# A change to a kernel

A Trainium2 kernel in raw Bass. Each change is traced through the code before it is run; then its result is given, and at the end why.

## The inputs

From the reference program:

~~~python
kernel_name = 'mk_adj_preln_d2_adj_64_622b4e'
~~~

The reference program's inputs, by name, type and shape:

~~~text
x: float32 [3327, 64]
adj: float32 [3327, 3327]
L0_gnn_weight: float32 [64, 64]
L0_gnn_bias: float32 [64]
L1_gnn_W: float32 [64, 64]
L1_gnn_Theta: float32 [64, 64]
L1_gnn_Wq: float32 [64, 64]
L1_gnn_bq: float32 [64]
L1_gnn_Wv: float32 [64, 64]
L1_gnn_bv: float32 [64]
~~~

## The kernel

This version passes the check below. Parts that the changes do not touch are left out, as marked.

~~~python
import concourse.bass as bass
from concourse import mybir
from contextlib import ExitStack
def bass_adj_preln_gnn_hypergraph(
    nc: bass.Bass,
    x: bass.AP,
    adj: bass.AP,
    l0_weight: bass.AP,
    l0_bias: bass.AP,
    W: bass.AP,
    Theta: bass.AP,
    Wq: bass.AP,
# ... lines 13 to 16 left out
):
# ... lines 18 to 21 left out
    U8 = mybir.dt.uint8
# ... lines 23 to 26 left out
    AX = mybir.AxisListType.X
    RMAX = bass.bass_isa.ReduceOp.max
    RADD = bass.bass_isa.ReduceOp.add
    N, D = x.shape
    P = 128
    B = (N + P - 1) // P
    NP = B * P
    LAST = N - (B - 1) * P
    PADCOLS = NP - N
    assert PADCOLS == 1 and B % 2 == 0
# ... lines 37 to 47 left out
    W_BIAS = MAX_NEIGH * STEP - OWN
    SUP_SCALE = 2.0 ** (127 - MAX_NEIGH)
    SG = 7
    NSG = B // SG
    TAIL = B - NSG * SG
    CHUNKS = [1] * 4 + [2] * ((B - 4) // 2)
    NCH = len(CHUNKS)
    RING = 5
    ROUND = NCH // RING
    assert NCH == ROUND * RING
    CHUNK_AT = [sum(CHUNKS[:c]) for c in range(NCH)]
# ... lines 59 to 64 stand in the diff
    HRS = 2 * RS
    HROUNDS = B // HRS
    assert B == HRS * HROUNDS + 2
    HB = B // 2
    EW = 2 * D + 1
    CW = NP // 8
    PW = 2 * CW
    PAIRS = NP // PW
    TILES_AT = [0, 2, 4, 7]
    SCORES_AT = [0, 2, 6, 2]
    SCORES_WAIT = [1, 4, 3, PAIRS + 2]
    GROUPS = (B + 3) // 4
# ... lines 77 to 86 left out
    SPLIT_HALF = ((0, HB), (HB, B))
# ... lines 88 to 90 left out
    with ctx:
# ... lines 92 to 95 left out
        H = sb("H", [P, B, NP], U8)
        X = sb("X", [P, B, D], F32)
        FEAT = sb("FEAT", [P, B, D], F32)
        PARTS = sb("PARTS", [P, B, 3 * D], BF16)
        XTb = sb("XTb", [P, NP], F32)
        ATT1 = sb("ATT1", [P, NP], F32)
        ARENA = sb("ARENA", [P, 16384], F32)
        XT = XTb[0:D, :]
        XT1 = XTb[0:D + 1, :]
        TMP1 = ATT1[:, 0:B * D].rearrange("p (b d) -> p b d", b=B)
        TMP2 = ATT1[:, B * D:2 * B * D].rearrange("p (b d) -> p b d", b=B)
        at = [0]
        def carve(words, dt=F32):
            a = ARENA[:, at[0]:at[0] + words]
            at[0] += words
            return a if dt == F32 else a.bitcast(dt)
        FST = carve(RING * SG * 2 * P).rearrange("p (r b c) -> p r b c", r=RING, b=SG)
        HS = carve(SG * NP // 4, U8).rearrange("p (b c) -> p b c", b=SG)
        assert at[0] <= 16384
        HTILE = (SG + 1) // 2 * P
        HTR = XTb[:, 0:2 * HTILE].bitcast(BF16).rearrange("p (h k c) -> p h k c", h=2, k=2)
        WTR = XTb[:, 2 * HTILE:4 * HTILE].bitcast(I16).rearrange("p (h k c) -> p h k c", h=2, k=2)
        SUM0 = XTb[:, 4 * HTILE:4 * HTILE + SG * D].rearrange("p (b d) -> p b d", b=SG)
        SUM1 = XTb[:, 4 * HTILE + SG * D:4 * HTILE + 2 * SG * D].rearrange("p (b d) -> p b d", b=SG)
        at[0] = 0
        QA = carve(NP // 2, FP16)
        E11 = carve(NP // 2, FP16)
        E22 = carve(NP // 2, FP16)
        ATT0 = carve(NP)
        XW = carve(B * D).rearrange("p (b d) -> p b d", b=B)
# ... lines 126 to 131 stand in the diff
        DUP = ATT1[:, :].rearrange("p (b d) -> p b d", b=B)
        SQUARES = ATT0[:, 0:B * D].rearrange("p (b d) -> p b d", b=B)
        XN = ATT0[:, B * D:2 * B * D].rearrange("p (b d) -> p b d", b=B)
# ... lines 135 to 140 stand in the diff
        fold = sb("fold", [P, P], F32)
        ones = sb("ones", [P, 1], F32)
        identF = sb("identF", [P, P], F32)
        half_ident = sb("half_ident", [P, P], BF16)
        ident = sb("ident", [P, P], BF16)
        mask_ident = sb("mask_ident", [P, P], BF16)
        count_first = sb("count_first", [P, P], BF16)
        count_next = sb("count_next", [P, P], BF16)
        zeros = sb("zeros", [P, 512], BF16)
        valid = sb("valid", [P, B], F32)
        far = sb("far", [P, B], F32)
# ... lines 152 to 166 left out
        MX = sb("MX", [P, 2, PAIRS + 1], F32)
        NEGM = sb("NEGM", [P, 2], F32)
        ZROW = sb("ZROW", [P, 2], F32)
        RZ = sb("RZ", [P, 2], F32)
# ... lines 171 to 176 left out
        PS = ctx.enter_context(nc.psum_tensor("PS", [P, 8, 512], F32))
        att_dram = nc.dram_tensor("att_row", [NP], F32)
        att_rows = att_dram[:].rearrange("(k q c) -> q k c", k=2, q=4)
        att_back = att_dram[:].rearrange("(b p) -> b p", p=P)
        hp_dram = nc.dram_tensor("h_pruned", [B, P, NP], U8)
# ... lines 182 to 186 left out
        vec_step = sem("vec_step")
# ... lines 188 to 197 left out
        q_evac = sem("q_evac")
# ... lines 199 to 234 left out
        tiles_loaded = [sem(f"tiles_loaded{k}") for k in range(4)]
# ... lines 236 to 245 left out
        s_masked = sem("s_masked")
        max_ready = sem("max_ready")
        z_ready = sem("z_ready")
        rz_ready = sem("rz_ready")
        col_done = sem("col_done")
# ... lines 251 to 269 left out
        held = {e: sem("held_" + e) for e in ("pe", "act", "dve", "pool", "sp")}
        block = ctx.enter_context(nc.Block())
        def hold(eng, name, s, value):
            eng.wait_ge(s, value)
            eng.sem_inc(held[name])
        def all_tiles(eng, body, size=RS):
            with eng.Fori(0, B // size) as n:
                for v in range(size):
                    body(n, n * size + v, v)
            for v in range(2):
                body(B // size, B // size * size + v, v)
        def all_tiles_ahead(eng, first, second):
            first(0, 0, 0)
            with eng.Fori(0, ROUNDS) as n:
                for v in range(RS):
                    first(n + (v + 1) // RS, n * RS + (v + 1), (v + 1) % RS)
                    second(n * RS + v, v)
            first(ROUNDS, B - 1, 1)
# ... lines 288 to 294 stand in the diff
        @block.sync
        def _(sp):
            sp.dma_start(X[:, 0:B - 1, :],
                         x[0:(B - 1) * P, :].rearrange("(b p) d -> p b d", p=P)).then_inc(x_loaded, 16)
            sp.wait_ge(pads_zeroed, 1)
            sp.dma_start(X[0:LAST, B - 1, :], x[(B - 1) * P:N, :]).then_inc(x_loaded, 16)
            def cols(c):
                first = B - CHUNK_AT[c] - CHUNKS[c]
                lo = first * P
                return lo, min(N, lo + CHUNKS[c] * P) - lo
            with sp.Fori(0, NSG) as sg:
                for c in range(NCH):
                    lo, w = cols(c)
                    hold(sp, "sp", cast_done, sg * NCH + (c + 1))
                    sp.dma_start(FST[:, c % RING, :, 0:w],
                                 adj[bass.ds(sg * (SG * P), SG * P), lo:lo + w]
                                 .rearrange("(b p) c -> p b c", p=P)).then_inc(adj_loaded[c % RING], 16)
            for c in range(NCH):
                lo, w = cols(c)
                r0 = NSG * SG * P
                sp.wait_ge(cast_done, NSG * NCH + c + 1)
                sp.dma_start(FST[:, c % RING, 0:TAIL - 1, 0:w],
# ... lines 317 to 319 left out
                sp.dma_start(FST[0:112, c % RING, TAIL - 1, 0:w], adj[r0:r0 + 112, lo:lo + w]).then_inc(adj_loaded[c % RING], 16)
                sp.dma_start(FST[112:LAST, c % RING, TAIL - 1, 0:w], adj[r0 + 112:N, lo:lo + w]).then_inc(adj_loaded[c % RING], 16)
            def load_pairs(source, used, base, per_tile=1):
                def load(n, i, k):
                    hold(sp, "sp", used, n * (RS * per_tile) + (base + (2 * k + 2) * per_tile))
                    sp.dma_start(HST[:, 2 * k:2 * k + 2, :], source(i)).then_inc(tiles_loaded[k], 16)
                with sp.Fori(0, ROUNDS) as n:
                    for k in range(2):
                        load(n, n * RS + 2 * k, k)
                load(ROUNDS, ROUNDS * RS, 0)
            def load_halves(hf, base):
                def load(i, k):
                    sp.dma_start(HSTH[:, 2 * k:2 * k + 2, :],
                                 hp_dram[bass.ds(i, 2), :, hf * HALF:(hf + 1) * HALF]
                                 .rearrange("b p c -> p b c")).then_inc(tiles_loaded[k], 16)
                for k in range(4):
                    load(2 * k, k)
                with sp.Fori(0, HROUNDS - 1) as n:
                    for k in range(4):
                        hold(sp, "sp", g_used, n * HRS + (base + 2 * k + 2))
                        load(n * HRS + (HRS + 2 * k), k)
                hold(sp, "sp", g_used, base + HRS * (HROUNDS - 1) + 2)
                load(B - 2, 0)
            def resident(i):
                return H[:, bass.ds(i, 2), :]
            def pruned(i):
                return hp_dram[bass.ds(i, 2), :, :].rearrange("b p c -> p b c")
            for L in range(LAYERS):
                if L == 0:
                    sp.wait_ge(kept, NCH + (NSG + 1) * NCH)
# ... lines 350 to 356 stand in the diff
                def store_pruned(n, i, v):
                    for u in range(2):
                        hold(sp, "sp", hp_ready, n * RS + (B * L + v + u + 3))
                        sp.dma_start(hp_dram[bass.ds(i + u, 1), :, :].rearrange("o p c -> p (o c)"),
                                     HPST[:, u, :]).then_inc(hp_stored[u], 16)
                sp.wait_ge(max_ready, RS + B * (L + 1))
                cos_load(0, 0, 0)
                cos_load(0, 2, 1)
                sp.wait_ge(rows_ready, L + 1)
                sp.dma_start(att_rows, ROWS[0:97:32, :, :]).then_inc(rows_stored, 16)
                sp.wait_ge(rows_stored, 16 * (L + 1))
                sp.dma_start(ATR[:, :], att_back).then_inc(rows_back, 16)
                with sp.Fori(0, ROUNDS - 1) as n:
# ... lines 370 to 372 left out
                cos_load(ROUNDS, B - 2, 0)
                for k in range(3):
                    store_pruned(ROUNDS - 1, B - 6 + 2 * k, 2 * k)
                sp.wait_ge(g_ready, RS + B * (L + 1))
                for u in range(2):
                    sp.wait_ge(hp_stored[u], 16 + 16 * HB * (L + 1))
                for hf in range(2):
                    if hf:
                        sp.wait_ge(g_used, RS + B * (2 * L + 1))
                    load_halves(hf, RS + B * (2 * L + hf))
                sp.wait_ge(g_used, RS + 2 * B * (L + 1))
                load_pairs(pruned, m_psum, B * L * PAIRS, per_tile=PAIRS)
            sp.wait_ge(feat_ready, 4 + LAYERS)
            sp.dma_start(out[0:(B - 1) * P, :].rearrange("(b p) d -> p b d", p=P), X[:, 0:B - 1, :]).then_inc(out_stored, 16)
            sp.dma_start(out[(B - 1) * P:N, :], X[0:LAST, B - 1, :]).then_inc(out_stored, 16)
            sp.wait_ge(out_stored, 32)
        @block.gpsimd
        def _(pool):
            step = [0]
            def link(ins):
                step[0] += 1
                ins.then_inc(constants_ready, 1)
                pool.wait_ge(constants_ready, step[0])
            pool.sem_inc(cast_done, RING)
            pool.sem_inc(kept, NCH)
            pool.sem_inc(g_ready, RS)
            nc.gpsimd.memset(X[:, B - 1, :], 0.0).then_inc(pads_zeroed, 1)
# ... lines 400 to 405 stand in the diff
            link(nc.gpsimd.memset(eps[:, 1:2], 0.0))
            link(nc.gpsimd.memset(eps[:, 2:3], W_BIAS))
            link(nc.gpsimd.memset(valid[:, :], 1.0))
            link(nc.gpsimd.affine_select(out=valid[:, :], in_=valid[:, :], compare_op=ALU.is_gt, fill=0.0, base=N,
                                         pattern=[[-P, B]], channel_multiplier=-1))
            link(nc.gpsimd.tensor_scalar(cast_by[:, :], valid[:, B - 1:B], H_BYTE, 0.0, ALU.mult, ALU.add))
            link(nc.gpsimd.tensor_scalar(far[:, :], valid[:, :], FAR, -FAR, ALU.mult, ALU.add))
            for m, rest, diag in ((identF, 0.0, 1.0), (ident, 0.0, 1.0), (half_ident, 0.0, 1.0 / H_FP8),
                                  (mask_ident, 0.0, MASK_OFF)):
                link(nc.gpsimd.memset(m[:, :], rest))
# ... lines 416 to 427 left out
            assert step[0] == CONSTANTS
            def cast(sg, c, nb):
                n = sg * NCH + (c + 1)
                lo = (B - CHUNK_AT[c] - CHUNKS[c]) * P
                w = min(N, lo + CHUNKS[c] * P) - lo
# ... lines 433 to 437 left out
                hold(pool, "pool", cols_used, n)
# ... lines 439 to 446 left out
            with pool.Fori(0, NSG) as sg:
# ... lines 448 to 451 left out
            def rows(used, ready, base, in_between=None):
                def one(n, i, v):
                    hold(pool, "pool", used, n * RS + (base + v + 1))
# ... lines 455 to 458 left out
                if in_between is None:
                    all_tiles(pool, one)
                    return
                with pool.Fori(0, ROUNDS - 2) as n:
# ... lines 463 to 465 left out
                for i in range((ROUNDS - 2) * RS, B):
# ... lines 467 to 470 left out
            sums = [0]
            def reduce_at(src, dst, op):
                sums[0] += 1
                across(sums[0], src, dst, op)
            for L in range(LAYERS):
                pool.wait_ge(feat_ready, 4 + L)
                if L == 0:
                    pool.wait_ge(l0_sum, NSG + 1)
                nc.gpsimd.memset(XTb[D:D + 1, :], 1.0).then_inc(ones_row, 1)
                reduce_at(SV[:, 0:1], SV[:, 0:1], RMAX)
                pool.wait_ge(parts_ready, 3 * L + 1)
                def in_between():
                    reduce_at(SQ[:, 0:1], SQ[:, 0:1], RMAX)
                    reduce_at(ST[:, 0:1], ST[:, 0:1], RMAX)
                rows(e_used, e_row_ready, B * L, in_between)
                def other(n, i, v):
                    pool.wait_ge(tiles_loaded[v // 2], loaded_at(L, 1, n, v // 2))
# ... lines 488 to 494 stand in the diff
                reduce_at(G1[:, 2:3], G1[:, 3:4], RADD)
                with pool.Fori(0, ROUNDS) as n:
                    for v in range(RS):
                        other(n + (v + 2) // RS, n * RS + (v + 2), (v + 2) % RS)
                reduce_at(G1[:, 4:5], G1[:, 5:6], RMAX)
                reduce_at(G1[:, 6:7], G1[:, 7:8], RADD)
                pool.wait_ge(parts_ready, 3 * L + 2)
                for hf in range(2):
                    rows(g_used, g_row_ready, B * (2 * L + hf))
        @block.scalar
        def _(act):
            act.sem_inc(deg_rows, 1)
            act.sem_inc(exp_done, 2)
            act.sem_inc(m_act, 2)
# ... lines 509 to 535 left out
            act.wait_ge(constants_ready, CONSTANTS)
            asked(STD[:, :], VAR[:, :], ACT.Sqrt, scale=1.0 / D, bias=eps[:, 0:1])
# ... lines 538 to 550 left out
            def exponents(sg, nb):
                for s in range(B):
                    for h in range(2):
                        w = halves(nb)[h][1] * P
                        act.wait_ge(acc_done, sg * B + (s + 1))
                        hold(act, "act", count_ready, sg * (2 * B) + (2 * s + h + 3))
                        nc.scalar.activation(WTR[:, h, s % 2, 0:w], PS[:, 2 + h, 0:w], ACT.Relu,
                                             bias=eps[:, 2:3]).then_inc(w_ready, 1)
                hold(act, "act", count_ready, sg * (2 * B) + (2 * B + 2))
                for h in range(2):
                    w = halves(nb)[h][1] * P
                    hold(act, "act", deg_psum, sg + 1)
                    last = nc.scalar.activation(ATT1[32 * h:32 * h + 1, bass.ds(sg * (halves(SG)[h][1] * P), w)], PS[32 * h:32 * h + 1, 2 + h, 0:w], ACT.Copy)
                last.then_inc(deg_rows, 1)
            with act.Fori(0, NSG) as sg:
                exponents(sg, SG)
            exponents(NSG, TAIL)
            for L in range(LAYERS):
                if L == 0:
                    squared_features(SQUARES, XN)
                    asked(STD[:, :], VAR[:, :], ACT.Sqrt, scale=1.0 / D, bias=eps[:, 0:1])
# ... lines 572 to 585 left out
                act.wait_ge(scale_ready, 3 * L + 2)
                nc.scalar.activation(QA, ATT1[:, :], ACT.Copy, scale=SQ[:, 2:3]).then_inc(q_high, 1)
                act.wait_ge(half_done, 3 * L + 1)
                for g in range(1, GROUPS, 2):
                    w = len(group(g)) * P
                    nc.scalar.activation(ATT0[:, 4 * P * g:4 * P * g + w], PS[:, g, 0:w],
                                         ACT.Copy).then_inc(et_evac_act, 1)
                for g in range(GROUPS):
                    w = len(group(g)) * P
                    act.wait_ge(fold_psum, GROUPS * L + g + 1)
                    nc.scalar.activation(E11[:, 4 * P * g:4 * P * g + w], PS[:, g, 0:w], ACT.Copy,
# ... lines 597 to 607 stand in the diff
                for g in range(GROUPS):
                    lo, hi = 4 * g, 4 * g + len(group(g))
                    act.wait_ge(dup_first, GROUPS * L + g + 1)
                    nc.scalar.activation(DUP[:, lo:hi, D:2 * D], DUP[:, lo:hi, 0:D], ACT.Copy).then_inc(dup_ready, 1)
                for g in range(GROUPS):
                    w = len(group(g)) * P
                    act.wait_ge(dup_psum, GROUPS * L + g + 1)
                    nc.scalar.activation(C11[:, 4 * P * g:4 * P * g + w], PS[:, g, 0:w], ACT.Copy, scale=COS_SCALE)
                    nc.scalar.activation(CA[0:D, 4 * P * g:4 * P * g + w], PS[0:D, g, 0:w], ACT.Copy,
                                         scale=COS_SCALE).then_inc(c_high, 1)
                act.wait_ge(off_ready, L + 1)
                def cos_exp(n, i, v):
                    u = v % 2
                    act.wait_ge(hp_ready, n * RS + (B * L + v + 1))
                    for q in range(2):
                        hold(act, "act", cos_psum, n * (2 * RS) + (2 * (B * L + v) + q + 1 + 2 * RS))
                        nc.scalar.activation(ATT[u][:, q * HALF:(q + 1) * HALF].rearrange("p (k c) -> p k c", k=4),
                                             PS[:, 4 * q:4 * q + 4, 0:CW], ACT.Exp, scale=1.0 / COS_UNIT,
                                             accum_out=ZC[:, u, q:q + 1]).then_inc(exp_done, 1)
                    hold(act, "act", exp_done, n * (2 * RS) + (2 * (B * L + v) + 4))
                    nc.scalar.activation(ZS[:, u, :], ZC[:, u, :], ACT.Identity, scale=TH[L], bias=OFF[:, bass.ds(i, 1)],
                                         accum_out=THR[:, u:u + 1]).then_inc(thr_done, 1)
                all_tiles(act, cos_exp)
                asked(EXPN[:, :], IMP[:, :], ACT.Exp, bias=G1[:, 5:6], accum_out=G1[:, 6:7])
# ... lines 632 to 639 left out
                def tile_out(n, i, v):
                    u = v % 2
                    act.wait_ge(msg_done, n * RS + (B * L + v + 1))
                    for g in (1, 3):
                        w = min(8 * P, NP - 8 * P * g)
                        hold(act, "act", m_psum, n * (RS * PAIRS) + ((B * L + v + RS) * PAIRS + g + 1))
# ... lines 646 to 648 left out
                all_tiles(act, tile_out)
                features_out()
        @block.vector
        def _(dve):
            chain = [0]
            def link(ins):
                chain[0] += 1
                ins.then_inc(vec_step, 1)
                dve.wait_ge(vec_step, chain[0])
            asks, sums, squares, xts, prods = [0], [0], [0], [0], [0]
# ... lines 659 to 662 left out
            def across(ins):
                sums[0] += 1
                ins.then_inc(node_to_pool, 1)
                dve.wait_ge(node_from_pool, sums[0])
            def per_node(v):
                return v[:, :].unsqueeze(2).to_broadcast([P, B, D])
            def layernorm_relu(squares_at, centred_at, meanwhile=None):
                link(nc.vector.tensor_reduce(MEAN[:, :], X[:, :, :], AX, ALU.add))
# ... lines 671 to 674 left out
                for k, (lo, hi) in enumerate(SPLIT):
                    squares[0] += 1
                    dve.wait_ge(squared, squares[0])
                    last = nc.vector.tensor_reduce(VAR[:, lo:hi], squares_at[:, lo:hi, :], AX, ALU.add)
# ... lines 679 to 709 left out
            dve.sem_inc(cos_psum, 2 * RS)
            dve.sem_inc(ht_ready, 2)
            dve.sem_inc(acc_free, 1)
            dve.sem_inc(s_masked, PAIRS)
            dve.sem_inc(max_ready, RS)
            dve.sem_inc(hp_ready, 2)
            dve.sem_inc(conn_done, 1)
            dve.sem_inc(hp_stored[0], 16)
            dve.sem_inc(hp_stored[1], 16)
            dve.sem_inc(m_vec, 2)
            dve.sem_inc(msg_taken, 1)
            dve.wait_ge(x_loaded, 32)
            layernorm_relu(TMP2, TMP1)
            dve.wait_ge(constants_ready, CONSTANTS)
# ... lines 724 to 740 left out
            def copies(sg, s, nb):
                for h in range(2):
# ... lines 743 to 745 left out
                    hold(dve, "dve", ht_psum, n)
                    nc.vector.tensor_copy(HTR[:, h, s % 2, 0:w], PS[:, h, 0:w]).then_inc(ht_ready, 1)
            def steps(sg, nb):
                for s in range(3, B):
                    copies(sg, s, nb)
                    for c in range(NCH):
# ... lines 752 to 755 left out
                        hold(dve, "dve", cast_done, sg * NCH + (c + 1 + RING))
                        nc.vector.tensor_copy(H[:, bass.ds(sg * SG, nb), lo:hi].bitcast(I32),
                                              HS[:, 0:nb, lo:hi].bitcast(I32)).then_inc(kept, 1)
            def sums_out(sg, nb):
                hold(dve, "dve", acc_done, sg * B + (B + 2))
                for k in range((nb + 1) // 2):
                    m = min(2, nb - 2 * k)
                    last = nc.vector.tensor_reduce(
                        SUM0[:, 2 * k:2 * k + m, :],
                        PS[:, 4 + k, 0:m * 3 * D].rearrange("p (b t d) -> p b d t", b=m, t=3), AX, ALU.add)
                last.then_inc(acc_free, 1)
            def add_to_x(sg, nb):
                hold(dve, "dve", acc_free, sg + 2)
                nc.vector.tensor_tensor(SUM1[:, 0:nb, :], SUM0[:, 0:nb, :],
                                        b0[:, :].unsqueeze(1).to_broadcast([P, nb, D]), ALU.add).then_inc(l0_biased, 1)
                hold(dve, "dve", l0_biased, sg + 1)
                rows = X[:, bass.ds(sg * SG, nb), :]
                nc.vector.tensor_tensor(rows, rows, SUM1[:, 0:nb, :], ALU.add).then_inc(l0_sum, 1)
# ... lines 774 to 776 left out
            with dve.Fori(0, NSG) as sg:
# ... lines 778 to 787 left out
            for L in range(LAYERS):
                if L == 0:
                    def degrees():
                        dve.wait_ge(deg_psum, NSG + 3)
                        for h, (b, nb) in enumerate(halves(SG)):
# ... lines 793 to 796 left out
                            first, rest = halves(TAIL)[h]
                            link(nc.vector.tensor_scalar(DEG[:, NSG * SG + first:NSG * SG + first + rest],
# ... lines 799 to 807 left out
                scaled(SV, nc.vector.tensor_reduce(SV[:, 0:1], LARGEST[:, 0:GROUPS], AX, ALU.max))
# ... lines 809 to 817 left out
                link(nc.vector.tensor_reduce(T_A[:, :], SQUARES, AX, ALU.add))
                ask(nc.vector.tensor_scalar(T_A[:, :], T_A[:, :], NORM_MIN, None, ALU.max))
                link(nc.vector.tensor_reduce(ST[:, 1:2], XW, mybir.AxisListType.XY, ALU.max, apply_absolute_value=True))
                for g in range(GROUPS):
                    w = len(group(g)) * P
                    dve.wait_ge(q_psum, GROUPS * L + g + 1)
                    link(nc.vector.tensor_reduce(LARGEST[:, g:g + 1], PS[:, 7, 0:w], AX, ALU.max,
                                                 apply_absolute_value=True))
                    nc.vector.tensor_copy(ATT1[:, 4 * P * g:4 * P * g + w], PS[:, 7, 0:w]).then_inc(q_evac, 1)
                dve.wait_ge(q_evac, GROUPS * (L + 1))
                scaled(SQ, nc.vector.tensor_reduce(SQ[:, 0:1], LARGEST[:, 0:GROUPS], AX, ALU.max))
                scaled(ST, nc.vector.tensor_copy(ST[:, 0:1], ST[:, 1:2]))
                dve.wait_ge(q_high, L + 1)
                link(nc.vector.scalar_tensor_tensor(QA[D:2 * D, :], ATT1[D:2 * D, :], SQ[D:2 * D, 2:3], QA[D:2 * D, :],
# ... lines 832 to 834 left out
                                             ALU.mult))
                dve.wait_ge(half_done, 3 * L + 1)
                for g in range(0, GROUPS, 2):
                    w = len(group(g)) * P
                    nc.vector.tensor_copy(ATT0[:, 4 * P * g:4 * P * g + w], PS[:, g, 0:w]).then_inc(et_evac, 1)
                for g in range(GROUPS):
                    w = len(group(g)) * P
                    c = slice(4 * P * g, 4 * P * g + w)
                    dve.wait_ge(e_high, GROUPS * L + g + 1)
                    last = nc.vector.scalar_tensor_tensor(E22[:, c], PS[:, g, 0:w], E_SCALE, E11[:, c],
# ... lines 845 to 852 stand in the diff
                        link(nc.vector.reciprocal(RZT[:, :], ZROW[:, u:u + 1]))
                        nc.vector.tensor_scalar(RZ[:, u:u + 1], RZT[:, :], valid[:, B - 1:B], None,
                                                ALU.mult).then_inc(rz_ready, 1)
# ... lines 856 to 862 stand in the diff
                    for q in range(PAIRS):
                        if q % 2 == 0:
                            dve.wait_ge(col_done, t * 2 + (q // 2 + 1))
                        hold(dve, "dve", s_psum, t * PAIRS + (q + 1))
                        for k, w in ((slice(0, 2), CW),) if q < PAIRS - 1 else ((slice(0, 1), CW), (slice(1, 2), CW - 1)):
                            nk = k.stop - k.start
# ... lines 869 to 891 stand in the diff
                ask(nc.vector.tensor_scalar(T_A[:, :], T_A[:, :], NORM_MIN, None, ALU.max))
                link(nc.vector.tensor_scalar(T_B[:, :], FMAG[:, :], 1e-8, None, ALU.max))
                link(nc.vector.reciprocal(T_B[:, :], T_B[:, :]))
                link(nc.vector.tensor_tensor(XN, FEAT[:, :, :], per_node(T_B), ALU.mult))
                dve.wait_ge(rows_psum, L + 1)
                link(nc.vector.tensor_scalar(T_A[:, :], PS[:, 6, 0:B], 0.5, None, ALU.mult))
                link(nc.vector.tensor_scalar(IMP[:, :], STR[:, :], 0.5, None, ALU.mult))
                link(nc.vector.tensor_tensor(IMP[:, :], IMP[:, :], T_A[:, :], ALU.add))
                def node_softmax(g, dst):
                    link(nc.vector.tensor_tensor(IMP[:, :], IMP[:, :], valid[:, :], ALU.mult))
                    link(nc.vector.tensor_tensor(IMP[:, :], IMP[:, :], far[:, :], ALU.add))
                    across(nc.vector.tensor_reduce(G1[:, g:g + 1], IMP[:, :], AX, ALU.max))
# ... lines 904 to 925 left out
                link(nc.vector.tensor_scalar(OFF[:, :], DEG[:, :], -0.5 * TH[L], 0.5 * TH[L] * N, ALU.mult, ALU.add))
                link(nc.vector.tensor_scalar(T_A[:, :], COMP[:, :], -FAR, FAR, ALU.mult, ALU.add))
                nc.vector.tensor_tensor(OFF[:, :], OFF[:, :], T_A[:, :], ALU.add).then_inc(off_ready, 1)
# ... lines 929 to 931 left out
                def prune(n, i, v):
# ... lines 933 to 935 left out
                    if v == 0:
                        dve.wait_ge(conn_done, n + ((ROUNDS + 1) * L + 1))
                    hold(dve, "dve", thr_done, t + 1)
                    nc.vector.tensor_scalar(HPST[:, u, :].bitcast(FP8), ATT[u], THR[:, u:u + 1], None,
                                            ALU.is_ge, ALU.add, accum_out=CN[:, v:v + 1],
                                            saturate=False).then_inc(hp_ready, 1)
                    if v == RS - 1 or (isinstance(i, int) and i == B - 1):
                        hold(dve, "dve", hp_ready, t + 3)
                        nc.vector.tensor_copy(CONN[:, bass.ds(i - v, v + 1)], CN[:, 0:v + 1]).then_inc(conn_done, 1)
                all_tiles(dve, prune)
                dve.wait_ge(conn_done, 1 + (ROUNDS + 1) * (L + 1))
# ... lines 947 to 964 left out
                for hf, (lo, hi) in enumerate(SPLIT_HALF):
                    dve.wait_ge(half_done, 3 * L + hf + 2)
                    for bank in range((HB + 2) // 3):
                        nb = min(3, HB - 3 * bank)
# ... lines 969 to 971 left out
                        last = nc.vector.tensor_reduce(TMP1[:, b:b + nb, :],
                                                       src[:, :, 0:2 * D].rearrange("p b (t d) -> p b d t", t=2), AX, ALU.add)
# ... lines 974 to 984 left out
                def tile_out(n, i, v):
# ... lines 986 to 988 left out
                    for g in (0, 2):
                        hold(dve, "dve", m_psum, t * PAIRS + (g + 1 + RS * PAIRS))
                        nc.vector.tensor_copy(HPT[u][:, 8 * P * g:8 * P * (g + 1)],
                                              PS[:, TILES_AT[g]:TILES_AT[g] + 2, :].rearrange("p k c -> p (k c)")).then_inc(m_vec, 1)
                def message(i, v):
                    hold(dve, "dve", msg_done, i + (B * L + 3))
                    nc.vector.tensor_reduce(FEAT[:, bass.ds(i, 1), :],
                                            PS[:, 6, 0:2 * D].rearrange("p (o t d) -> p o d t", o=1, t=2),
                                            AX, ALU.add).then_inc(msg_taken, 1)
# ... lines 998 to 1001 left out
                    nc.vector.scalar_tensor_tensor(FEAT[:, lo:hi, :],
                                                   PS[:, g, 0:(hi - lo) * D].rearrange("p (b d) -> p b d", d=D), 0.0,
                                                   per_node(DV)[:, lo:hi, :], ALU.max, ALU.mult).then_inc(prod_evac, 1)
                dve.wait_ge(prod_evac, GROUPS * (L + 1))
                if L < LAYERS - 1:
                    dve.sem_inc(feat_ready)
            nc.vector.tensor_tensor(X[:, :, :], X[:, :, :], FEAT[:, :, :], ALU.add).then_inc(feat_ready, 1)
        @block.tensor
        def _(pe):
            pe.sem_inc(cols_used, NCH)
# ... lines 1012 to 1018 stand in the diff
            xts = [0]
            def features(ready):
                for g in range(GROUPS):
                    ready(g)
                    for k, b in enumerate(group(g)):
                        last = nc.tensor.transpose(PS[0:D, g, k * P:(k + 1) * P], FEAT[:, b, :], identF[:, :])
                    last.then_inc(xt_psum, 1)
            def normalised(n):
                def ready(g):
                    for k, (lo, hi) in enumerate(SPLIT):
# ... lines 1029 to 1045 left out
            def add(o, lhsT, rhs):
                return nc.tensor.matmul(o, lhsT, rhs, start=False, stop=True, skip_group_check=True)
            pe.wait_ge(constants_ready, CONSTANTS)
# ... lines 1049 to 1052 left out
            def l0_group(sg, nb):
                def accumulate(s, inc_cols):
                    jb = B - 1 - s
                    pe.wait_ge(w_ready, sg * (2 * B) + (2 * s + 2))
                    for b in range(nb):
# ... lines 1058 to 1060 left out
                        last = add(PS[:, 4 + b // 2, o:o + 3 * D],
# ... lines 1062 to 1065 left out
                def transpose(s, h):
# ... lines 1067 to 1070 left out
                    hold(pe, "pe", ht_ready, sg * (2 * B) + (2 * s + h + 1))
# ... lines 1072 to 1077 left out
                def count(s, h):
# ... lines 1079 to 1085 left out
                    else:
                        pe.wait_ge(w_ready, sg * (2 * B) + (2 * s + h - 1))
                        add(PS[:, 2 + h, 0:w], count_next[:, :], HTR[:, h, (s - 1) % 2, 0:w])
                        last = add(PS[:, 2 + h, 0:w], count_first[:, :], tile)
# ... lines 1090 to 1105 left out
                for h in range(2):
                    w = halves(nb)[h][1] * P
                    last = add(PS[:, 2 + h, 0:w], count_next[:, :], HTR[:, h, (B - 1) % 2, 0:w])
                last.then_inc(deg_psum, 1)
            with pe.Fori(0, NSG) as sg:
# ... lines 1111 to 1121 left out
            for h in range(2):
                for j in range(NSG * halves(SG)[h][1] + halves(TAIL)[h][1]):
                    last = nc.tensor.matmul(PS[:, 7 - h, j:j + 1], ATT1[32 * h:32 * h + 1, j * P:(j + 1) * P],
                                            ones[32 * h:32 * h + 1, :], start=True, stop=True)
                last.then_inc(deg_psum, 1)
            for L in range(LAYERS):
# ... lines 1128 to 1133 left out
                for i in range(B):
                    pe.wait_ge(e_row_ready, B * L + i + 1)
                    for g in range(GROUPS):
                        w = len(group(g)) * P
                        last = add(PS[:, g, 0:w], PROW[:, i % RS, 0:2 * D],
                                   H[:, i, 4 * P * g:4 * P * g + w].bitcast(FP8))
                    last.then_inc(e_used, 1)
                    if i % 2 == 0 and i // 2 < GROUPS:
                        g = i // 2
                        w = len(group(g)) * P
                        if L or g:
                            pe.wait_ge(q_evac, GROUPS * L + g)
                        nc.tensor.matmul(PS[:, 7, 0:w], wqq[:, :], XT1[:, 4 * P * g:4 * P * g + w],
                                         start=True, stop=True).then_inc(q_psum, 1)
                pe.wait_ge(q_evac, GROUPS * (L + 1))
                zero_bank(7, P).then_inc(half_done, 1)
                for g in range(GROUPS):
                    w = len(group(g)) * P
                    if g % 2 == 0:
                        pe.wait_ge(et_evac, (GROUPS + 1) // 2 * L + g // 2 + 1)
                    else:
                        pe.wait_ge(et_evac_act, GROUPS // 2 * L + g // 2 + 1)
                    nc.tensor.matmul(PS[:, g, 0:w], fold[:, :], ATT0[:, 4 * P * g:4 * P * g + w],
                                     start=True, stop=True).then_inc(fold_psum, 1)
                def scores(i, q):
                    pe.wait_ge(s_masked, i * PAIRS + (B * L * PAIRS + SCORES_WAIT[q]))
                    for rhs in (E11, E22):
                        for k in range(2):
                            c = 2 * q + k
# ... lines 1163 to 1200 stand in the diff
                pe.wait_ge(stacks_ready, 2 * L + 2)
                def cosines(n, i, v):
                    pe.wait_ge(g_ready, i + (B * L + 1 + RS))
                    for q in range(2):
                        hold(pe, "pe", exp_done, i * 2 + (2 * B * L + q + 1))
                        for k in range(4):
                            c = 4 * q + k
                            nc.tensor.matmul(PS[:, c, 0:CW], mask_ident[:, :],
                                             GST[:, v, c * CW:(c + 1) * CW].bitcast(FP8), start=True, stop=False)
                        for rhs in (C11, C22):
                            for k in range(4):
                                c = 4 * q + k
                                last = nc.tensor.matmul(PS[:, c, 0:CW], CA[:, bass.ds(i * P, P)],
                                                        rhs[:, c * CW:(c + 1) * CW], start=False, stop=rhs is C22)
                        last.then_inc(cos_psum, 1)
                all_tiles(pe, cosines)
                pe.wait_ge(parts_ready, 3 * L + 2)
                for hf in range(2):
                    if hf:
                        pe.wait_ge(half_evac, 2 * L + 1)
                    for bank in range((HB + 2) // 3):
                        zero_bank(bank, min(3, HB - 3 * bank) * EW)
                    def edges(n, i, v):
                        pe.wait_ge(tiles_loaded[v // 2], loaded_at(L, 2 + hf, n, v // 2))
                        hold(pe, "pe", g_row_ready, i + (B * (2 * L + hf) + 1))
                        for j in range(HB):
                            o = (j % 3) * EW
                            last = add(PS[:, j // 3, o:o + EW], HSTH[:, v, j * P:(j + 1) * P].bitcast(FP8),
                                       PROW[:, v % RS, 0:EW])
                        last.then_inc(g_used, 1)
                    all_tiles(pe, edges, HRS)
                    zero_bank(7, P).then_inc(half_done, 1)
                def transposes(n, i, v):
                    for g in range(PAIRS):
                        if g == 0:
                            pe.wait_ge(tiles_loaded[v // 2], loaded_at(L, 4, n, v // 2))
                        hold(pe, "pe", (m_vec, m_act)[g % 2], i * 2 + (2 * B * L + g // 2 + 1))
                        for b in range(8 * g, min(8 * g + 8, B)):
                            last = nc.tensor.matmul(PS[:, TILES_AT[g] + (b % 8) // 4, (b % 4) * P:(b % 4 + 1) * P],
                                                    HST[:, v, b * P:(b + 1) * P].bitcast(FP8), ident[:, :],
                                                    start=True, stop=True)
                        last.then_inc(m_psum, 1)
                def messages(i, v):
                    pe.wait_ge(m_vec, i * 2 + (2 * B * L + 4))
                    pe.wait_ge(m_act, i * 2 + (2 * B * L + 4))
                    pe.wait_ge(msg_taken, i + (B * L + 1))
                    for b in range(B):
                        last = nc.tensor.matmul(PS[:, 6, 0:2 * D], HPT[v % 2][:, b * P:(b + 1) * P],
                                                AHALVES[:, b, :], start=b == 0, stop=b == B - 1)
                    last.then_inc(msg_done, 1)
                pe.wait_ge(parts_ready, 3 * L + 3)
# ... lines 1252 to 1258 stand in the diff
def kernel(**inputs):
    import numpy as _np
    import concourse.bacc as _bacc
    from concourse import mybir as _mybir
    from concourse.bass_utils import run_bass_kernel_spmd as _run
    nc = _bacc.Bacc("TRN2", target_bir_lowering=False, num_devices=1)
    arrays, args = {}, []
    for name in _INS:
        a = _np.ascontiguousarray(inputs[name])
        arrays[f"in_{name}_dram"] = a
        args.append(nc.dram_tensor(f"in_{name}_dram", a.shape, _mybir.dt.from_np(a.dtype), kind="ExternalInput").ap())
# ... lines 1270 to 1275 left out
~~~

## The check

Each version is built for the chip and then run in the instruction-level simulator with its race detector on. The run must end, and the outputs must be finite and agree with the reference within bounds. A version can fail by a data race, a semaphore race, a deadlock, NaN or inf, wrong values, a read of memory that it has not written, or a refusal by the build. The simulator fills memory that was never written with NaN and refuses most reads of bytes that still belong to an earlier tile.

## Change 1, to the kernel above

~~~diff
--- before.py
+++ after.py
@@ -59,6 +59,9 @@
     CHUNK_OF = {CHUNK_AT[c] + k: c for c in range(NCH) for k in range(CHUNKS[c])}
     RS = 4
     ROUNDS = B // RS
+    ARS = 6
+    AROUNDS = B // ARS
+    assert B == ARS * AROUNDS + 2
     assert B == RS * ROUNDS + 2
     PAIR0, PAIR1 = ROUNDS + 1, ROUNDS
     HALF = NP // 2
@@ -126,6 +129,7 @@
         HST = carve(RS * NP // 4, U8).rearrange("p (u c) -> p u c", u=RS)
         HSTH = HST.rearrange("p u c -> p (u c)").rearrange("p (u c) -> p u c", u=HRS)
         HPST = carve(2 * NP // 4, U8).rearrange("p (u c) -> p u c", u=2)
+        AHST = ARENA[:, at[0] - ARS * NP // 4:at[0]].bitcast(U8).rearrange("p (u c) -> p u c", u=ARS)
         assert at[0] <= 16384
         CA, C11, C22 = QA, E11, E22
         ROWS = HPST.rearrange("p u c -> p (u c)").bitcast(F32)[:, 0:2 * CW].rearrange("p (k c) -> p k c", k=2)
@@ -135,6 +139,7 @@
         AHALVES = ATT0[:, NP // 2:NP].bitcast(FP16).rearrange("p (b d) -> p b d", b=B)
         GST = XTb[:, :].bitcast(U8).rearrange("p (u c) -> p u c", u=RS)
         ATT = [ATT0, ATT1[:, :]]
+        SCORES = [ATT0, ATT1[:, :], XTb[:, :]]
         HPT = [ATT0.bitcast(BF16)[:, 0:NP], ATT1[:, 0:NP // 2].bitcast(BF16)]
         HALVES = PARTS[:, :, 0:2 * D].bitcast(FP16)
         PROW = sb("PROW", [P, RS, 2 * D + 2], FP16)
@@ -288,7 +293,8 @@
             second(B - 2, 0)
             second(B - 1, 1)
         HLOADS = (HROUNDS + 1,) + (HROUNDS,) * 3
-        LOADS = ((PAIR0, PAIR1, 0, 0), (PAIR0, PAIR1, 0, 0), HLOADS, HLOADS, (PAIR0, PAIR1, 0, 0))
+        ALOADS = (AROUNDS + 1, AROUNDS, AROUNDS, 0)
+        LOADS = (ALOADS, (PAIR0, PAIR1, 0, 0), HLOADS, HLOADS, (PAIR0, PAIR1, 0, 0))
         def loaded_at(L, step, n, k):
             before = L * sum(c[k] for c in LOADS) + sum(c[k] for c in LOADS[:step])
             return n * 16 + 16 * (before + 1)
@@ -350,7 +356,16 @@
                     sp.wait_ge(acc_done, 2 + B * (NSG + 1))
                 else:
                     sp.wait_ge(m_psum, (RS + B * L) * PAIRS)
-                load_pairs(resident, max_ready, B * L)
+                def att_load(i, k):
+                    sp.dma_start(AHST[:, 2 * k:2 * k + 2, :], resident(i)).then_inc(tiles_loaded[k], 16)
+                for k in range(3):
+                    att_load(2 * k, k)
+                with sp.Fori(0, AROUNDS - 1) as n:
+                    for k in range(3):
+                        hold(sp, "sp", max_ready, n * ARS + (RS + B * L + 2 * k + 2))
+                        att_load(n * ARS + (ARS + 2 * k), k)
+                sp.wait_ge(max_ready, RS + B * L + (AROUNDS - 1) * ARS + 2)
+                att_load(B - 2, 0)
                 def cos_load(n, i, k):
                     hold(sp, "sp", g_ready, n * RS + (B * L + 2 * k + 2))
                     sp.dma_start(HST[:, 2 * k:2 * k + 2, :], resident(i)).then_inc(tiles_loaded[k], 16)
@@ -400,6 +415,7 @@
             link(nc.gpsimd.memset(HS[:, :, N:NP], 0))
             link(nc.gpsimd.memset(PROW[:, :, 2 * D:2 * D + 2], 1.0))
             link(nc.gpsimd.memset(wwv[D:D + 1, 0:D], 0.0))
+            link(nc.gpsimd.memset(XTb[:, NP - PADCOLS:NP], 0.0))
             link(nc.gpsimd.memset(ones[:, :], 1.0))
             link(nc.gpsimd.memset(zeros[:, :], 0.0))
             link(nc.gpsimd.memset(eps[:, 0:1], LN_EPS))
@@ -488,7 +504,7 @@
                     hold(pool, "pool", cos_psum, n * (2 * RS) + (2 * (B * L + v) + 2))
                     nc.gpsimd.tensor_scalar(GST[:, v, :], HST[:, v, :], -1.0, H_BYTE,
                                             ALU.mult, ALU.add).then_inc(g_ready, 1)
-                pool.wait_ge(q_evac, GROUPS * (L + 1))
+                pool.wait_ge(col_done, 6 + 2 * B * (L + 1))
                 for v in range(2):
                     other(0, v, v)
                 reduce_at(G1[:, 0:1], G1[:, 1:2], RMAX)
@@ -597,11 +613,11 @@
                                          scale=E_SCALE).then_inc(e_high, 1)
                 nc.scalar.activation(WARM[:, :], eps[:, 1:2], ACT.Exp)
                 def att_exp(n, i, v):
-                    u = v % 2
-                    hold(act, "act", max_ready, n * RS + (B * L + v + 1 + RS))
-                    nc.scalar.activation(ATT[u][:, 0:N], ATT[u][:, 0:N], ACT.Exp, bias=NEGM[:, u:u + 1],
+                    u, w = v % 2, v % 3
+                    hold(act, "act", max_ready, i + (B * L + 1 + RS))
+                    nc.scalar.activation(SCORES[w][:, 0:N], SCORES[w][:, 0:N], ACT.Exp, bias=NEGM[:, u:u + 1],
                                          accum_out=ZROW[:, u:u + 1]).then_inc(z_ready, 1)
-                all_tiles(act, att_exp)
+                all_tiles(act, att_exp, ARS)
                 asked(FMAG[:, :], T_A[:, :], ACT.Sqrt)
                 nc.scalar.activation(WARM[:, :], eps[:, 1:2], ACT.Exp)
                 asked(EXPN[:, :], IMP[:, :], ACT.Exp, bias=G1[:, 1:2], accum_out=G1[:, 2:3])
@@ -845,8 +861,7 @@
                                                           ALU.mult, ALU.subtract)
                 last.then_inc(stacks_ready, 1)
                 dve.wait_ge(stacks_ready, 2 * L + 1)
-                def weight(i, v):
-                    u = v % 2
+                def weight(i, u):
                     t = i + B * L
                     if isinstance(i, int) and i == B - 1:
                         dve.wait_ge(z_ready, t + 1)
@@ -856,7 +871,10 @@
                     else:
                         hold(dve, "dve", z_ready, t + 1)
                         nc.vector.reciprocal(RZ[:, u:u + 1], ZROW[:, u:u + 1]).then_inc(rz_ready, 1)
-                def masked(n, i, v, before=True):
+                def maximum(i, u):
+                    hold(dve, "dve", s_masked, (i + B * L) * PAIRS + 2 * PAIRS)
+                    nc.vector.tensor_reduce(NEGM[:, u:u + 1], MX[:, u, :], AX, ALU.max, negate=True).then_inc(max_ready, 1)
+                def masked(n, i, v, behind=2):
                     u = v % 2
                     t = i + B * L
                     dve.wait_ge(tiles_loaded[v // 2], loaded_at(L, 0, n, v // 2))
@@ -869,23 +887,26 @@
                             c = q * PW + k.start * CW
                             m = q + k.start
                             last = nc.vector.tensor_tensor_reduce(
-                                out=ATT[u][:, c:c + nk * w].rearrange("p (k c) -> p k c", k=nk),
+                                out=SCORES[v % 3][:, c:c + nk * w].rearrange("p (k c) -> p k c", k=nk),
                                 in0=PS[:, SCORES_AT[q] + k.start:SCORES_AT[q] + k.stop, 0:w],
-                                in1=HST[:, v, c:c + nk * w].rearrange("p (k c) -> p k c", k=nk),
+                                in1=AHST[:, v, c:c + nk * w].rearrange("p (k c) -> p k c", k=nk),
                                 scale=UNDO[:, 0:1], scalar=-3e38, op0=ALU.mult, op1=ALU.max,
                                 accum_out=MX[:, u, m:m + 1])
                         last.then_inc(s_masked, 1)
-                        if q == PAIRS - 2 and before:
-                            weight(i - 1, (v - 1) % RS)
-                    hold(dve, "dve", s_masked, t * PAIRS + 2 * PAIRS)
-                    nc.vector.tensor_reduce(NEGM[:, u:u + 1], MX[:, u, :], AX, ALU.max, negate=True).then_inc(max_ready, 1)
-                masked(0, 0, 0, before=False)
-                with dve.Fori(0, ROUNDS) as n:
-                    for v in range(RS):
-                        masked(n + (v + 1) // RS, n * RS + (v + 1), (v + 1) % RS)
-                masked(ROUNDS, B - 1, 1)
+                        if q == 0 and behind:
+                            maximum(i - 1, 1 - u)
+                        if q == 0 and behind > 1:
+                            weight(i - 2, u)
+                masked(0, 0, 0, behind=0)
+                masked(0, 1, 1, behind=1)
+                with dve.Fori(0, AROUNDS) as n:
+                    for v in range(2, ARS + 2):
+                        masked(n + v // ARS, n * ARS + v, v % ARS)
+                maximum(B - 1, 1)
+                weight(B - 2, 0)
+                dve.wait_ge(col_done, 6 + 2 * (B * L + B - 2))
                 weight(B - 1, 1)
-                dve.wait_ge(col_done, 4 + 2 * B * (L + 1))
+                dve.wait_ge(col_done, 6 + 2 * B * (L + 1))
                 nc.vector.tensor_scalar(ROWS, PS[:, 4:6, 0:CW], 1.0 / N, None, ALU.mult).then_inc(rows_ready, 1)
                 link(nc.vector.tensor_tensor(SQUARES, FEAT[:, :, :], FEAT[:, :, :], ALU.mult))
                 link(nc.vector.tensor_reduce(T_A[:, :], SQUARES, AX, ALU.add))
@@ -1012,7 +1033,7 @@
             pe.sem_inc(count_ready, 2)
             pe.sem_inc(acc_done, 2)
             pe.sem_inc(e_used, RS)
-            pe.sem_inc(col_done, 4)
+            pe.sem_inc(col_done, 6)
             pe.sem_inc(g_used, RS)
             pe.sem_inc(m_psum, RS * PAIRS)
             pe.sem_inc(msg_done, 2)
@@ -1163,38 +1184,38 @@
                             last = nc.tensor.matmul(PS[:, SCORES_AT[q] + k, 0:CW], QA[:, bass.ds(i * P, P)],
                                                     rhs[:, c * CW:(c + 1) * CW], start=rhs is E11, stop=rhs is E22)
                     last.then_inc(s_psum, 1)
-                def column_sums(i, u, k):
+                def column_sums(i, v, k):
                     if k == 0:
                         pe.wait_ge(rz_ready, i + (B * L + 1))
                     for q in range(4):
                         c = 4 * k + q
-                        last = add(PS[32 * q:32 * q + 1, 4 + k, 0:CW], RZ[:, u:u + 1],
-                                   ATT[u][:, c * CW:(c + 1) * CW])
+                        last = add(PS[32 * q:32 * q + 1, 4 + k, 0:CW], RZ[:, v % 2:v % 2 + 1],
+                                   SCORES[v % 3][:, c * CW:(c + 1) * CW])
                     last.then_inc(col_done, 1)
-                def attention(i, u, first=False, second=False, last=False):
+                def attention(i, v, sums=True, last=False):
                     scores(i, 1)
                     scores(i, 2)
-                    if not (first or second):
-                        column_sums(i - 2, u, 1)
+                    if sums:
+                        column_sums(i - 2, (v - 2) % ARS, 0)
                     scores(i, 3)
                     if not last:
                         scores(i + 1, 0)
-                    if not first:
-                        column_sums(i - 1, 1 - u, 0)
+                    if sums:
+                        column_sums(i - 2, (v - 2) % ARS, 1)
                 pe.wait_ge(stacks_ready, 2 * L + 1)
                 for bank in (4, 5):
                     zero_bank(bank, CW)
                 scores(0, 0)
-                attention(0, 0, first=True)
-                attention(1, 1, second=True)
-                with pe.Fori(0, HB - 2) as n:
-                    for u in range(2):
-                        attention(n * 2 + (2 + u), u)
-                attention(B - 2, 0)
-                attention(B - 1, 1, last=True)
-                column_sums(B - 2, 0, 1)
-                for k in range(2):
-                    column_sums(B - 1, 1, k)
+                for i in range(2):
+                    attention(i, i, sums=False)
+                with pe.Fori(0, AROUNDS - 1) as n:
+                    for v in range(2, ARS + 2):
+                        attention(n * ARS + v, v % ARS)
+                for i in range(B - ARS, B):
+                    attention(i, i % ARS, last=i == B - 1)
+                for i in range(B - 2, B):
+                    for k in range(2):
+                        column_sums(i, i % ARS, k)
                 pe.wait_ge(rows_back, 16 * (L + 1))
                 nc.tensor.transpose(PS[:, 6, 0:B], ATR[:, :], identF[0:B, 0:B]).then_inc(rows_psum, 1)
                 doubled(L)
@@ -1252,7 +1273,7 @@
                 all_tiles_ahead(pe, transposes, messages)
                 features(lambda g: pe.wait_ge(msg_taken, 1 + B * L + 4 * g + len(group(g))))
                 product(wth[:, :])
-CONSTANTS = 30
+CONSTANTS = 31
 _INS = ["x", "adj", "L0_gnn_weight", "L0_gnn_bias", "L1_gnn_W", "L1_gnn_Theta", "L1_gnn_Wq", "L1_gnn_bq",
         "L1_gnn_Wv", "L1_gnn_bv"]
 _OUTS = [((3327, 64), "float32")]
~~~

### Trace

1. Hunks in order:
- Constants: `ARS = 6`, `AROUNDS`, an assert.
- `AHST`: a six-slot U8 view of the end of the carved ARENA.
- `SCORES`: three fp32 score buffers (ATT0, ATT1, XTb).
- `ALOADS` replaces step 0 of `LOADS`, which feeds `tiles_loaded[0..2]`.
- sync: `att_load` replaces `load_pairs(resident, ...)`.
- gpsimd: one more constant memset, on XTb's pad column; the wait before `other` moves from `q_evac` to `col_done`.
- scalar: `att_exp` uses three buffers and rounds of six.
- vector: `maximum` and `weight` are deferred by one and two tiles.
- tensor: `col_done` starts at 6; column sums trail by two tiles.
- `CONSTANTS = 31`.

2. Shapes. N=3327, B=26, NP=3328, CW=416, PW=832, PAIRS=4. `assert B == ARS * AROUNDS + 2` gives 6·4+2 = 26. The carve in words is QA, E11 and E22 at 1664 each, ATT0 3328, XW 1664, which sums to 9984. HST takes 3328 (to 13312) and HPST 1664 (to 14976). AHST needs 6·832 = 4992 words and starts at 9984, so it is exactly HST plus HPST and stays clear of XW. Slots 0–3 are HST; slots 4 and 5 are HPST.

3. Can a load into slots 4 and 5 hit live HPST or older bytes? In layer 0 the region held HS and FST; the sync queue first waits `kept` in full and `acc_done, 2 + B * (NSG + 1)`. In layer 1 the previous uses are ROWS, read by a DMA whose `rows_stored` was waited, and the pruned stores, waited by `sp.wait_ge(hp_stored[u], 16 + 16 * HB * (L + 1))`. HST's last readers are covered by the `m_psum` wait. Within the layer, ROWS is written by the vector queue after its own masked reads and the full `col_done` wait. Later `cos_load` waits `max_ready, RS + B * (L + 1)`. Closed.

4. Load counts. k=0: 1+3+1 = 5; k=1: 4; k=2: 4, matching `ALOADS = (5, 4, 4, 0)`. Reloading with tile 6+2k at n=0 waits `max_ready` ≥ RS+BL+2k+2, so tiles 2k and 2k+1 are finished. The last load, tiles 24 and 25, waits RS+BL+20, so tiles 18 and 19 are finished. Each wait also implies the slot's previous load was consumed, so no two loads in flight share a `tiles_loaded`, which the Trainium skill's DMA page warns about. Consumer `masked(n + v // ARS, n * ARS + v, v % ARS)` covers 2..7 at n=0 and ends at 20..25 at n=3. Tile 25 has slot 1, k=0, n=4: the fifth increment.

5. SCORES reuse. Tile t writes buffer t%3, last read by column sums of t−3. With a start of 6, sums (j,k) bring `col_done` to 6+2j+k+1. For j=t−3 this is 2t+1 for k=0 and 2t+2 for k=1. The vector wait is `t * 2 + (q // 2 + 1)`: 2t+1 before q=0,1 (columns 0–1663, exactly k=0) and 2t+2 before q=2,3. Tile 3 waits 7 and 8; tile 25 waits 51 and 52, tile 22's sums. Layer 1 adds 52 on both sides. Six is divisible by 3 and 2, so `v % 3` and `v % 2` stay true to the tile number; `(v - 2) % ARS` for v=0 gives 4, correct for tile 4 beside tile 6.

6. Is XTb free during attention? XT1 is read by the q matmuls; the vector queue waits `q_evac, GROUPS * (L + 1)` before it gets there. Earlier products precede those matmuls in PE order, and the skill's TensorE page has matmuls completing in program order. In the old code the pool's wait before it overwrote XTb as GST was that same `q_evac` one. Now the pool waits `col_done, 6 + 2 * B * (L + 1)`: every column sum, hence every exponent and masked write, is complete. The sync queue's attention loads do not depend on that wait, so it adds no cycle.

7. Who writes SCORES[2]'s column 3327? `masked` writes CW−1 columns last and the exponent covers `0:N`, yet the column sums read all 3328. In layer 0 the new memset zeroes it on 128 partitions. HTR, WTR, SUM0 and SUM1 end at word 2944, below it. In layer 1 rows beyond XT1 hold GST slot 3's bytes 3324–3327, written for every row with 0 or H_BYTE. H_BYTE's value is in a left-out line; bytes of an ordinary fp8 constant give a finite fp32. That column reaches only the padded node, which IMP multiplies by `valid`. The memset is one more `link`, so 30 becomes 31, with every consumer waiting CONSTANTS.

8. NEGM has two slots. `maximum(i-1)` in `masked(i)` overwrites tile i−3's value; `weight(i-3)` in `masked(i-1)` already waited that tile's `z_ready`. At the end `maximum(25,1)` overwrites tile 23's, and `weight(23)` ran in `masked(25)`. ZROW: the exponent of tile i follows `maximum(i)`, issued after `weight(i-2)` read the slot on the in-order vector queue. Both close.

9. RZ has two slots. `weight(i-2)` overwrites tile i−4's; `masked(i)` at q=0 waited tile i−3's first sums, which follow all of tile i−4's. `weight(24)` needs tile 22's sums: the wait of 52 covers them. `weight(25)` waits `6 + 2 * (B * L + B - 2)`, meaning tile 23's sums are done. Closed.

10. MX deserves suspicion. `masked(i)` q=0 now writes MX[u,0] before `weight(i-2)` observes anything after `maximum(i-2)` read that slot. Is the write ordered after the read? `maximum(i-2)` precedes `masked(i-1)` q=1 in the vector queue. `scores(i-1,3)` waits `s_masked` (i−1)·4+6, which includes that q=1, and `scores(i,0)` follows it on PE. The `s_psum` wait of `masked(i)` q=0 therefore carries the completion of an instruction later than the read in a strict FIFO. Closed. The read after write is held by `s_masked` (i−1)·4+8, the whole of tile i−1.

11. Deadlock trip. PE issues scores of tile 0, then (1,0). `masked(0)` runs. Attention(1) needs `s_masked` 8 (tile 0 done), then 10; `masked(1)` does q=0, `maximum(0)`, then the rest. Attention(2) reaches `column_sums(0,0)` needing `rz_ready` 1: `weight(0)` sits after `masked(2)` q=0, whose scores were issued in attention(1), and needs exponent 0, already released by `maximum(0)`. Scores(2,3) waits 14, i.e. tile 2's q=0,1, and scores(2,1) is already out. `masked(3)` q=2 needs `col_done` 8, issued at the end of attention(2).
Last trip: column sums 23 need `weight(23)` inside `masked(25)` after q=0, whose scores came from attention(24). Then `maximum(25)`, `weight(24)`, the `col_done` wait for tile 23, `weight(25)`, and sums 24 and 25. No cycle.

12. PSUM: column sums stay in banks 4 and 5, zeroed before; scores use 0–3, 6 and 7 under unchanged waits. PE loops: tiles 0,1; 2..19; 20..25; each once. New operands are fp32 SBUF for matmul and activation, U8 SBUF beside one PSUM input for the vector op, all legal.

13. Forecast: a pass. The riskiest new access is XTb as third score buffer, closed by the pool's `col_done` wait, `q_evac` and the pad memset; MX closes through `SCORES_WAIT[3]`. What remains open is uses of XTb, HPST or `col_done` in left-out lines.

Verdict before the run: it passes the check (chance of passing: 85 in 100).

### Result

The version passed the check.

## Why change 1 passed

A near version failed with a data race:

~~~text
RaceCondition: Single-core race (core 0)
WRITE(RZ) without proper synchronization with prior op READ(RZ) which is PE instruction #2727, but this WRITE is only synchronized with PE instructions through #2723.
Prior Instruction I-8074 :  PE Matmult out=[dt.float32@PS_set+395776:[[4096, 1], [1, 416]]] in=[dt.float32@XTb_set+2912:[[3328, 128], [1, 416]], dt.float32@RZ_set+1:[[2, 128], [1, 1]]] start_tensor_calc=False stop_tensor_calc=True tile_size=(128, 32) tile_position=(0, 96)  update:S[col_done]++1
[cut]
~~~

From that version to this one:

~~~diff
--- before.py
+++ after.py
@@ -905,4 +905,5 @@
                 maximum(B - 1, 1)
                 weight(B - 2, 0)
+                dve.wait_ge(col_done, 6 + 2 * (B * L + B - 2))
                 weight(B - 1, 1)
                 dve.wait_ge(col_done, 6 + 2 * B * (L + 1))
~~~

`RZ` has two slots, so `weight(B - 1, 1)` overwrites the value that tile 23's column sums read. Inside the loop, `weight(i - 2, u)` replaces tile i−4's value after `masked` of tile i has waited `col_done` 2i+1, which is tile i−3's first sum. PE issues that sum after both sums of tile i−4.

At the tail no later `masked` supplies that wait. `weight(B - 2, 0)` is covered: tile 25's wait of 52 means both sums of tile 22. For tile 25 the vector queue had otherwise only `s_psum` for `scores(25,3)`, and in the last `attention` call `column_sums(i - 2, (v - 2) % ARS, 1)` comes right after it.

The near version lacks only `dve.wait_ge(col_done, 6 + 2 * (B * L + B - 2))`. Its message names a PE read of `RZ_set+1` with `XTb_set+2912`. As 2912 = 7·416, that is q=3, k=1 of a tile in the third buffer, likely tile 23. PE #2727 ends that group of four, and #2723 is likely the last matmul of `scores(25,3)`.

With L=0 the line waits for 54 = 6 + 2·23 + 2. The deciding rule, from the message: a compute write over a slot that another compute engine has read must be synchronized with the other engine's last read of it.

On a chip. No chip run of this version is shown, and a pass in the simulator leaves that open.

The trace in hindsight. The forecast was right. Step 9 decided it: the two `RZ` slots, the reader of each, and the wait that means "tile 23's sums are done". One remark in step 3 is off: `FST` takes 5·7·256 = 8960 words and ends below word 9984, where `AHST` starts, so of the two only `HS` lay in that region; the step's conclusion stands. The pass settles, for the simulator, step 13's doubt about left-out uses of `XTb`, `HPST` and `col_done`. It also settles step 7's pad column, whose layer 1 case rested on the unprinted value of `H_BYTE`; step 7 said so. Step 13 ranked `XTb` as riskiest, while the near version's run points to the tail wait that step 9 had closed.

To carry over. When consumers are moved to trail by two tiles over a two-slot buffer, redo the tail separately: where the loop's waits that covered slot reuse no longer run there and no earlier wait covers the last reader, the last write needs its own wait that covers the last reader.
